# A change to a kernel

A Trainium2 kernel in Tile for eight cores. Each change is traced through the code before it is run; then its result is given, and at the end why.

## The inputs

From the reference program:

~~~python
kernel_name = 'mk_conv_seq_d2_conv_nchw384_70bf76'
~~~

The reference program's inputs, by name, type and shape, before any split over the cores:

~~~text
x: bfloat16 [8, 384, 32, 32]
L0_conv_w_qkv: bfloat16 [1152, 384]
L0_conv_b_qkv: bfloat16 [1152]
L0_conv_w_proj: bfloat16 [384, 384]
L0_conv_b_proj: bfloat16 [384]
L0_conv_g1: bfloat16 [384]
L0_conv_beta1: bfloat16 [384]
L0_conv_g2: bfloat16 [384]
L0_conv_beta2: bfloat16 [384]
L0_conv_w_fc1: bfloat16 [1536, 384]
L0_conv_b_fc1: bfloat16 [1536]
L0_conv_w_fc2: bfloat16 [384, 1536]
L0_conv_b_fc2: bfloat16 [384]
L1_conv_dw_w: bfloat16 [384, 1, 7, 7]
L1_conv_dw_b: bfloat16 [384]
L1_conv_ln_w: bfloat16 [384]
L1_conv_ln_b: bfloat16 [384]
L1_conv_w1: bfloat16 [384, 1536]
L1_conv_b1: bfloat16 [1536]
L1_conv_grn_gamma: bfloat16 [1536]
L1_conv_grn_beta: bfloat16 [1536]
L1_conv_w2: bfloat16 [1536, 384]
L1_conv_b2: bfloat16 [384]
~~~

## The kernel

This version passes the check below.

~~~python
from collections import deque
import concourse.bass as bass
from concourse import mybir
from concourse.libnrt import PhysicalAddress, get_dma_mask_from_physical, logical_to_physical_core_id
from concourse.masks import make_identity
BF = mybir.dt.bfloat16
F32 = mybir.dt.float32
I32 = mybir.dt.int32
ACT = mybir.ActivationFunctionType
OP = mybir.AluOpType
AX = mybir.AxisListType
ENG = mybir.EngineType
C = 384
HID = 1536
NT = 1024
HT = 512
SCALE = 48 ** -0.5
SAFE = 1e25
PW = 38
PR = 40
CHUNKS = ((0, 13), (13, 23), (23, 32))
def input_shard_spec():
    return {"x": (("core_a", "core_b", "hbm"), None, None, None)}
class Filler:
    def __init__(self):
        self.q = deque()
        self.budget = 0.0
        self.last = -100
    def add(self, cost, fn, dl, gap=0):
        self.q.append((cost, fn, dl, gap))
    def _pop(self, now):
        cost, fn, _, _ = self.q.popleft()
        fn()
        self.budget -= cost
        self.last = now
    def force(self, now):
        while any(u[2] <= now for u in self.q):
            self._pop(now)
    def pump(self, now):
        cum, need = 0.0, 0.0
        for cost, _, dl, _ in self.q:
            cum += cost
            need = max(need, cum / max(1, dl - now))
        self.budget = min(self.budget, 0.0) + need
        while self.q and self.budget > 0 and now - self.last >= self.q[0][3]:
            self._pop(now)
    def flush(self):
        while self.q:
            self._pop(0)
def kernel(tc, ins, outs):
    nc = tc.nc
    out = outs[0]
    V, S, G, T, SY = nc.vector, nc.scalar, nc.gpsimd, nc.tensor, nc.sync
    with tc.sbuf_pool(name="const", bufs=1) as cp, tc.sbuf_pool(name="main", bufs=1) as mp, \
            tc.psum_pool(name="ps", bufs=2) as pp, \
            tc.tile_pool(name="dram", bufs=1, space=bass.MemoryType.DRAM) as dp:
        l0bg = tc.sbuf_pool(name="l0b", bufs=1, side="right")
        lb = l0bg.__enter__()
        l0ag = tc.sbuf_pool(name="l0a", bufs=1)
        la = l0ag.__enter__()
        def mm(dt=F32):
            return pp.tile([128, 512], dt, name="mm", tag="mm", bufs=2)
        pag = tc.psum_pool(name="pa", bufs=2)
        pa = pag.__enter__()
        late = {"n": 0, "pool": None}
        def mml():
            late["n"] += 1
            if late["n"] % 4 == 0:
                return mm()
            return late["pool"].tile([128, 512], F32, name="mml", tag="mml", bufs=6)
        x = mp.tile([128, 3, NT], BF, name="x")
        xin = ins["x"][0].rearrange("(t p) h w -> p t (h w)", p=128)
        stE = cp.tile([128, 128], BF, name="stE")
        V.memset(stE[:], 0.0)
        V.memset(stE[0:4, 48:49], 1.0)
        V.memset(stE[0:4, 112:113], 1.0)
        ones = cp.tile([128, 128], BF, name="ones")
        V.memset(ones[:], 1.0)
        SY.dma_start(out=x[:, :, 0:HT], in_=xin[:, :, 0:HT])
        bq = ins["L0_conv_b_qkv"]
        S.dma_start(out=stE[8:11, :], in_=ins["L0_conv_g1"].rearrange("(t p) -> t p", p=128))
        S.dma_start(out=stE[11:14, :], in_=ins["L0_conv_beta1"].rearrange("(t p) -> t p", p=128))
        SY.dma_start(out=x[:, :, HT:], in_=xin[:, :, HT:])
        for (r0, o0) in ((0, C), (4, 0)):
            S.dma_start(out=stE[r0:r0 + 4, :].rearrange("m (e s) -> m e s", s=64)[:, :, 0:48],
                        in_=bq[o0:o0 + C].rearrange("(m e d) -> m e d", e=2, d=48))
        wqkv = la.tile([128, 3, 3 * C], BF, name="wqkv")
        SY.dma_start_transpose(out=wqkv[:], in_=ins["L0_conv_w_qkv"][:, :])
        S.dma_start(out=stE[14:17, :], in_=bq[2 * C:3 * C].rearrange("(t p) -> t p", p=128))
        S.preload_act_table_set("natural_log_exp_and_others")
        ident = cp.tile([128, 128], BF, name="ident")
        make_identity(nc, ident[:])
        epsc = {}
        for e in (1e-5, 1e-6):
            epsc[e] = cp.tile([128, 1], F32, name=f"eps{len(epsc)}")
            G.memset(epsc[e][:], e)
        wqk = la.tile([128, 3, 8, 2, 64], BF, name="wqk")
        for kt in range(3):
            G.memset(wqk[:, kt, :, :, 48:64], 0.0)
        vt = la.tile([128, 8, 8, 50], BF, name="vt")
        G.memset(vt[:, :, :, 48:49], 1.0)
        identf = cp.tile([128, 128], F32, name="identf")
        G.tensor_copy(out=identf[:], in_=ident[:])
        wproj = lb.tile([128, 3, C], BF, name="wproj")
        wf1 = lb.tile([128, 3, HID], BF, name="wf1")
        wf2 = lb.tile([128, 12, C], BF, name="wf2")
        w1 = cp.tile([128, 3, HID], BF, name="w1")
        w2 = cp.tile([128, 12, C], BF, name="w2")
        SY.dma_start_transpose(out=wproj[:], in_=ins["L0_conv_w_proj"][:, :])
        SY.dma_start_transpose(out=wf1[:], in_=ins["L0_conv_w_fc1"][:, :])
        SY.dma_start_transpose(out=wf2[:], in_=ins["L0_conv_w_fc2"][:, :])
        SY.dma_start(out=w1[:], in_=ins["L1_conv_w1"].rearrange("(t p) d -> p t d", p=128))
        SY.dma_start(out=w2[:], in_=ins["L1_conv_w2"].rearrange("(t p) d -> p t d", p=128))
        wsel = cp.tile([128, 12, 2, 7], BF, name="wsel")
        G.memset(wsel[:], 0.0)
        dw = ins["L1_conv_dw_w"].rearrange("(g c) o kh kw -> c g (o kh) kw", c=32)
        for s in range(4):
            for gy in range(2):
                if s + 4 * gy < 7:
                    SY.dma_start(out=wsel[32 * s:32 * s + 32, :, gy, :], in_=dw[:, :, s + 4 * gy, :])
        names = ["L0_conv_b_proj", "L0_conv_g2", "L0_conv_beta2", "L0_conv_b_fc1", "L0_conv_b_fc2", "L1_conv_dw_b",
                 "L1_conv_ln_w", "L1_conv_ln_b", "L1_conv_b1", "L1_conv_grn_gamma", "L1_conv_grn_beta", "L1_conv_b2"]
        stA = cp.tile([128, 128], BF, name="stA")
        G.memset(stA[:], 0.0)
        col = {}
        r = 0
        for n in names:
            k = ins[n].shape[0] // 128
            G.dma_start(out=stA[r:r + k, :], in_=ins[n].rearrange("(t p) -> t p", p=128))
            col[n] = r
            r += k
        yp = cp.tile([128, 3, PR, PW], BF, name="yp")
        G.memset(yp[:], 0.0)
        vecE = cp.tile([128, 32], F32, name="vecE")
        vecs = cp.tile([128, 128], F32, name="vecs")
        def vc(n, i):
            return vecs[:, col[n] + i: col[n] + i + 1]
        mask = cp.tile([128, 32], BF, name="mask")
        wc = cp.tile([128, 12, 14, 32], BF, name="wc")
        gbeta = cp.tile([128, 12], BF, name="gbeta")
        b2p = cp.tile([128, 3], F32, name="b2p")
        def late_vecs():
            tpA = mm(BF)
            T.transpose(tpA[:, 0:128], stA[:], ident[:])
            V.tensor_copy(out=vecs[:], in_=tpA[:, 0:128])
            V.tensor_copy(out=gbeta[:], in_=vecs[:, col["L1_conv_grn_beta"]:col["L1_conv_grn_beta"] + 12])
            G.tensor_tensor(out=mask[:], in0=ident[:, 0:32], in1=ident[:, 32:64], op=OP.add)
            G.tensor_tensor(out=mask[:], in0=mask[:], in1=ident[:, 64:96], op=OP.add)
            G.tensor_tensor(out=mask[:], in0=mask[:], in1=ident[:, 96:128], op=OP.add)
            for g in range(12):
                G.tensor_tensor(out=wc[:, g], in0=mask[:].unsqueeze(1).broadcast_to([128, 14, 32]),
                                in1=wsel[:, g].rearrange("p a b -> p (a b)").unsqueeze(2).broadcast_to([128, 14, 32]),
                                op=OP.mult)
        def emit_b2():
            ps = mm()
            for co in range(3):
                for k in range(12):
                    T.matmul(ps[:, co:co + 1], lhsT=w2[:, k, co * 128:(co + 1) * 128], rhs=gbeta[:, k:k + 1],
                             start=k == 0, stop=k == 11)
            V.tensor_tensor(out=b2p[:], in0=ps[:, 0:3], in1=vecs[:, col["L1_conv_b2"]:col["L1_conv_b2"] + 3], op=OP.add)
        def layernorm(n, src, dst, gcol, bcol, eps, alloc, act_help=False):
            st = {}
            def sums():
                st["ps"] = ps = alloc()
                for ct in range(3):
                    T.matmul(ps[:, 0:n], lhsT=ones[:], rhs=src(ct), start=ct == 0, stop=ct == 2)
                st["xc"] = xc = mp.tile([128, 3, HT], BF, name="xc", tag="ln_xc", bufs=2)
                sq = mp.tile([128, 3, HT], BF, name="sq", tag="ln_sq", bufs=2)
                st["sq"] = sq
                for ct in range(3):
                    V.scalar_tensor_tensor(out=xc[:, ct, 0:n], in0=ps[:, 0:n], scalar=-1.0 / C, in1=src(ct), op0=OP.mult,
                                           op1=OP.add)
                    if act_help:
                        S.activation(out=sq[:, ct, 0:n], in_=xc[:, ct, 0:n], func=ACT.Square)
                    else:
                        V.tensor_tensor(out=sq[:, ct, 0:n], in0=xc[:, ct, 0:n], in1=xc[:, ct, 0:n], op=OP.mult)
            def sqs():
                st["ps2"] = ps2 = alloc()
                for ct in range(3):
                    T.matmul(ps2[:, 0:n], lhsT=ones[:], rhs=st["sq"][:, ct, 0:n], start=ct == 0, stop=ct == 2)
            def fin():
                xc, ps2 = st["xc"], st["ps2"]
                lnv = mp.tile([128, HT], F32, name="lnv", tag="ln_v", bufs=2)
                rs = mp.tile([128, HT], BF, name="rs", tag="ln_r", bufs=2)
                S.activation(out=lnv[:, 0:n], in_=ps2[:, 0:n], func=ACT.Ln, bias=epsc[eps][:], scale=1.0 / C)
                S.activation(out=rs[:, 0:n], in_=lnv[:, 0:n], func=ACT.Exp, scale=-0.5)
                for ct in range(3):
                    V.tensor_tensor(out=xc[:, ct, 0:n], in0=xc[:, ct, 0:n], in1=rs[:, 0:n], op=OP.mult)
                    if act_help and ct == 1:
                        S.activation(out=dst(ct), in_=xc[:, ct, 0:n], func=ACT.Identity, scale=gcol(ct), bias=bcol(ct))
                    else:
                        V.tensor_scalar(out=dst(ct), in0=xc[:, ct, 0:n], scalar1=gcol(ct), scalar2=bcol(ct), op0=OP.mult,
                                        op1=OP.add)
            return sums, sqs, fin
        xn = mp.tile([128, 3, NT], BF, name="xn")
        qk = la.tile([128, 8, NT], BF, name="qk")
        h = lb.tile([128, 12, HT], BF, name="h")
        ot = lb.tile([128, 3, NT], BF, name="ot")
        otok = la.tile([128, 4, C], BF, name="otok")
        db = mp.tile([128, 2, 2, 4, 2, 4], F32, name="db")
        sl = [slice(0, HT), slice(HT, NT)]
        ordered = tc.manual_schedule(engines={ENG.PE, ENG.Activation})
        ordered.__enter__()
        tpE = mm(BF)
        ln1 = [layernorm(HT, (lambda ct, f=f: x[:, ct, sl[f]]), (lambda ct, f=f: xn[:, ct, sl[f]]),
                         lambda ct: vecE[:, 8 + ct:9 + ct], lambda ct: vecE[:, 11 + ct:12 + ct], 1e-5, mm, f == 0) for f in range(2)]
        def wqk_copy(m, eng):
            o0 = 96 * m
            for kt in range(3):
                eng(out=wqk[:, kt, m, :, 0:48], in_=wqkv[:, kt, o0:o0 + 96].rearrange("p (e d) -> p e d", d=48))
        ln1[0][0]()
        wqk_copy(4, S.copy)
        wqk_copy(0, S.copy)
        T.transpose(tpE[:, 0:128], stE[:], ident[:])
        V.tensor_copy(out=vecE[:], in_=tpE[:, 0:32])
        ln1[0][1]()
        ln1[0][2]()
        for m in (5, 1, 6, 2, 7, 3):
            wqk_copy(m, G.tensor_copy)
        def qk_unit(m, f):
            ps = mm()
            for kt in range(3):
                T.matmul(ps[:], lhsT=wqk[:, kt, m].rearrange("p e d -> p (e d)"), rhs=xn[:, kt, sl[f]], start=kt == 0, stop=kt == 2)
            bcol = (m - 4) if m >= 4 else 4 + m
            V.tensor_scalar(out=qk[:, m, sl[f]], in0=ps[:], scalar1=vecE[:, bcol:bcol + 1], scalar2=None, op0=OP.add)
        def v_unit(t):
            ps = mm()
            for kt in range(3):
                T.matmul(ps[:, 0:C], lhsT=xn[:, kt, t * 128:(t + 1) * 128], rhs=wqkv[:, kt, 2 * C:3 * C],
                         start=kt == 0, stop=kt == 2)
            V.tensor_copy(out=vt[:, t, :, 0:48], in_=ps[:, 0:C].rearrange("p (h d) -> p h d", h=8))
        qk_unit(4, 0)
        qk_unit(0, 0)
        ln1[1][0]()
        def fallback(qb):
            with tc.For_i(0, 4, hint_engines=()) as p:
                kc = la.tile([128, NT], BF, name="kc", tag="kc", bufs=1)
                qc = la.tile([128, HT], BF, name="qc", tag="qc", bufs=1)
                vcur = la.tile([128, 8, 2, 50], BF, name="vcur", tag="vcur", bufs=1)
                V.tensor_copy(out=kc[:], in_=qk[:, bass.ds(p + 4, 1), :].rearrange("p o n -> p (o n)"))
                V.tensor_copy(out=qc[:], in_=qk[:, bass.ds(p, 1), sl[qb]].rearrange("p o n -> p (o n)"))
                V.tensor_copy(out=vcur[:], in_=vt[:, :, bass.ds(p * 2, 2), :])
                rm = la.tile([128, 8], F32, name="rm", tag="rm", bufs=1)
                for e in range(2):
                    hp = slice(64 * e, 64 * e + 48)
                    for t in range(4):
                        two = la.tile([128, 2], F32, name="two", tag="two", bufs=2)
                        for kh in range(2):
                            ps = mm()
                            T.matmul(ps[:], lhsT=qc[hp, t * 128:(t + 1) * 128], rhs=kc[hp, sl[kh]], start=True, stop=True)
                            V.tensor_reduce(out=two[:, kh:kh + 1], in_=ps[:], axis=AX.X, op=OP.max)
                        V.tensor_reduce(out=rm[:, e * 4 + t:e * 4 + t + 1], in_=two[:], axis=AX.X, op=OP.max, negate=True)
                ps = mm()
                T.transpose(ps[0:8, 0:128], rm[:], identf[:])
                rmT = la.tile([8, 128], BF, name="rmT", tag="rmT", bufs=1)
                V.tensor_copy(out=rmT[:], in_=ps[0:8, 0:128])
                for e in range(2):
                    SY.dma_start(out=qc[64 * e + 48:64 * e + 49, :].rearrange("o (t q) -> o t q", t=4),
                                 in_=rmT[4 * e:4 * e + 4, :])
                for e in range(2):
                    hp = slice(64 * e, 64 * e + 49)
                    Pf = la.tile([128, 8, HT], BF, name="Pf", tag="Pf", bufs=1)
                    for kt in range(8):
                        ps = mm()
                        T.matmul(ps[:], lhsT=kc[hp, kt * 128:(kt + 1) * 128], rhs=qc[hp, :], start=True, stop=True)
                        S.activation(out=Pf[:, kt], in_=ps[:], func=ACT.Exp, scale=SCALE)
                    o = mm()
                    ov = o[:].rearrange("p (q d) -> p q d", d=128)
                    for q in range(4):
                        for kt in range(8):
                            T.matmul(ov[:, q, 0:49], lhsT=Pf[:, kt, q * 128:(q + 1) * 128],
                                     rhs=vcur[:, kt, e, 0:49],
                                     start=kt == 0, stop=kt == 7)
                    rf = la.tile([128, 4, 1], F32, name="rf", tag="rf", bufs=2)
                    V.reciprocal(out=rf[:], in_=ov[:, :, 48:49])
                    V.tensor_tensor(out=otok[:, :, bass.ds(p * 96 + e * 48, 48)], in0=ov[:, :, 0:48],
                                    in1=rf[:].broadcast_to([128, 4, 48]), op=OP.mult)
        def av_groups(qb, p, P):
            o = pa.tile([128, 2, 4, 64], F32, name="o", tag="o", bufs=2)
            for e in range(2):
                for q in range(4):
                    for kt in range(8):
                        T.matmul(o[:, e, q, 0:49], lhsT=P[:, kt, e, q * 128:(q + 1) * 128],
                                 rhs=vt[:, kt, 2 * p + e, 0:49], start=kt == 0, stop=kt == 7)
                    if e == 0 or q < 3:
                        yield
            V.tensor_copy(out=db[:, qb, 0, p], in_=o[:, :, :, 48])
            V.reciprocal(out=db[:, qb, 1, p], in_=db[:, qb, 0, p])
            for e in range(2):
                V.tensor_tensor(out=otok[:, :, p * 96 + e * 48:p * 96 + e * 48 + 48], in0=o[:, e, :, 0:48],
                                in1=db[:, qb, 1, p, e].unsqueeze(2).broadcast_to([128, 4, 48]), op=OP.mult)
        def flag_max(qb):
            dm = mp.tile([128, 1], F32, name=f"dm{qb}")
            V.tensor_reduce(out=dm[:], in_=db[:, qb].rearrange("p k a e q -> p (k a e q)"), axis=AX.X, op=OP.max)
            return dm
        def flag_calc(qb, dm):
            nT = mm()
            T.transpose(nT[0:1, 0:128], dm[:], identf[:])
            nm2 = mp.tile([1, 1], F32, name=f"nm{qb}")
            V.tensor_reduce(out=nm2[:], in_=nT[0:1, 0:128], axis=AX.X, op=OP.max)
            flag = mp.tile([1, 1], I32, name=f"flag{qb}")
            V.tensor_scalar(out=flag[:], in0=nm2[:], scalar1=SAFE, scalar2=None, op0=OP.is_gt)
            return flag
        def guard(qb, flag):
            fv = nc.values_load(flag[0:1, 0:1], engines=[ENG.PE, ENG.Activation, ENG.DVE, ENG.SP, ENG.Pool], min_val=0, max_val=1,
                                skip_runtime_bounds_check_because="a comparison result")
            with tc.If(fv != 0):
                fallback(qb)
        def o_transpose(qb, ct):
            tp = mm(BF)
            for q in range(4):
                T.transpose(tp[:, q * 128:(q + 1) * 128], otok[:, q, ct * 128:(ct + 1) * 128], ident[:])
            V.tensor_scalar(out=ot[:, ct, sl[qb]], in0=tp[:], scalar1=vecE[:, 14 + ct:15 + ct], scalar2=None, op0=OP.add)
        def proj(f, co):
            ps = mm()
            for kt in range(3):
                T.matmul(ps[:], lhsT=wproj[:, kt, co * 128:(co + 1) * 128], rhs=ot[:, kt, sl[f]], start=kt == 0, stop=kt == 2)
            V.scalar_tensor_tensor(out=x[:, co, sl[f]], in0=ps[:], scalar=vc("L0_conv_b_proj", co), in1=x[:, co, sl[f]],
                                   op0=OP.add, op1=OP.add)
        def fc1(f, m, alloc):
            ps = alloc()
            for kt in range(3):
                T.matmul(ps[:], lhsT=wf1[:, kt, m * 128:(m + 1) * 128], rhs=xn[:, kt, sl[f]], start=kt == 0, stop=kt == 2)
            return ps
        def fc1_pre(m):
            ps = fc1(0, m, mm)
            V.tensor_scalar(out=h[:, m], in0=ps[:], scalar1=vc("L0_conv_b_fc1", m), scalar2=None, op0=OP.add)
        def fc2(f, co):
            ps = mml()
            for k in range(12):
                T.matmul(ps[:], lhsT=wf2[:, k, co * 128:(co + 1) * 128], rhs=h[:, k], start=k == 0, stop=k == 11)
            V.scalar_tensor_tensor(out=yp[:, co, 3 + 16 * f:19 + 16 * f, 3:35],
                                   in0=ps[:].rearrange("p (r w) -> p r w", w=32), scalar=vc("L0_conv_b_fc2", co),
                                   in1=x[:, co, sl[f]].rearrange("p (r w) -> p r w", w=32), op0=OP.add, op1=OP.add)
        def ln2(f, alloc):
            return layernorm(HT, lambda ct: x[:, ct, sl[f]], lambda ct: xn[:, ct, sl[f]],
                             lambda ct: vc("L0_conv_g2", ct), lambda ct: vc("L0_conv_beta2", ct), 1e-5, alloc)
        fl = Filler()
        fl.add(0.8, lambda: qk_unit(5, 0), 4)
        fl.add(0.8, lambda: qk_unit(1, 0), 4)
        for t in range(4):
            fl.add(0.6, lambda t=t: v_unit(t), 6)
        fl.add(0.8, ln1[1][1], 6)
        fl.add(0.0, ln1[1][2], 6)
        fl.add(0.8, lambda: qk_unit(4, 1), 8)
        fl.add(0.8, lambda: qk_unit(5, 1), 12)
        for t in range(4, 8):
            fl.add(0.6, lambda t=t: v_unit(t), 12)
        for p in range(2, 4):
            fl.add(0.8, lambda p=p: qk_unit(4 + p, 0), 8 * p)
            fl.add(0.8, lambda p=p: qk_unit(p, 0), 8 * p)
            fl.add(0.8, lambda p=p: qk_unit(4 + p, 1), 8 * p + 4)
        fl.add(0.3, late_vecs, 26)
        for p in range(4):
            fl.add(0.8, lambda p=p: qk_unit(p, 1), 32 + 2 * p)
        slots = [(s, kt) for k0 in (0, 4) for s in (0, 1) for kt in range(k0, k0 + 4)]
        slots += [(s, kt) for s in range(2, 8) for kt in range(8)]
        avs = {12 + i: (0, 2) for i in range(4)}
        for s in range(1, 7):
            for i in range(1, 8):
                avs[8 * (s + 1) + i] = (s, 2 if i == 4 else 1)
        for i in range(1, 8):
            avs[32 + i] = (3, 2 if i < 5 else 0)
        Ps, avg = {}, {}
        for now, (st, kt) in enumerate(slots):
            qb, p = st // 4, st % 4
            if st not in Ps:
                Ps[st] = la.tile([128, 8, 2, HT], BF, name="P", tag="P", bufs=2)
                avg[st] = av_groups(qb, p, Ps[st])
            fl.force(now)
            s = pa.tile([128, 2, HT], F32, name="s", tag="s", bufs=2)
            for e in range(2):
                last_mm = T.matmul(s[:, e], lhsT=qk[64 * e:64 * e + 48, 4 + p, kt * 128:(kt + 1) * 128],
                                   rhs=qk[64 * e:64 * e + 48, p, sl[qb]], start=True, stop=True)
            S.activation(out=Ps[st][:, kt], in_=s[:], func=ACT.Exp, scale=SCALE)
            if now in avs:
                for _ in range(avs[now][1]):
                    next(avg[avs[now][0]], None)
            if now == 36:
                dm = flag_max(0)
            if now == 38:
                flag0 = flag_calc(0, dm)
            if now == 41:
                guard(0, flag0)
                for ct in range(3):
                    fl.add(0.3, lambda ct=ct: o_transpose(0, ct), 44)
                for co in range(3):
                    fl.add(0.8, lambda co=co: proj(0, co), 47, 1 if co == 0 else 0)
                a, b, c = ln2(0, mm)
                fl.add(0.8, a, 49, 1)
                fl.add(0.8, b, 52, 3)
                fl.add(0.0, c, 53, 1)
                for m in range(6):
                    fl.add(0.8, lambda m=m: fc1_pre(m), 64, 3 if m == 0 else 0)
            fl.pump(now)
        fl.flush()
        def fc1_gelu(f, m, alloc):
            ps = fc1(f, m, alloc)
            S.activation(out=h[:, m], in_=ps[:], func=ACT.Gelu, bias=vc("L0_conv_b_fc1", m))
        S.preload_act_table_set("gelu_and_others")
        fc1_gelu(0, 6, mm)
        for _ in avg[7]:
            pass
        dm = flag_max(1)
        pag.__exit__(None, None, None)
        pbg = tc.psum_pool(name="pb", bufs=6, reuse_waits="tile")
        late["pool"] = pbg.__enter__()
        fc1_gelu(0, 7, mm)
        fc1_gelu(0, 8, mm)
        flag1 = flag_calc(1, dm)
        for m in range(9, 12):
            fc1_gelu(0, m, mml)
        for i in range(2):
            S.activation(out=h[:, 3 * i:3 * i + 3], in_=h[:, 3 * i:3 * i + 3], func=ACT.Gelu)
        S.preload_act_table_set("natural_log_exp_and_others")
        guard(1, flag1)
        for ct in range(3):
            o_transpose(1, ct)
        for co in range(3):
            proj(1, co)
        a, b, c = ln2(1, mml)
        a()
        fc2(0, 0)
        b()
        c()
        S.preload_act_table_set("gelu_and_others")
        fc2(0, 1)
        fc2(0, 2)
        D = dp.tile([C, PR * PW], BF, name="ypd")
        Dw = D[:].rearrange("(t p) n -> p t n", p=128)
        Dr = D[:].rearrange("(g c) n -> c g n", c=32)
        def ypd_write(co, r0, r1):
            SY.dma_start(out=Dw[:, co, r0 * PW:r1 * PW], in_=yp[:, co, r0:r1].rearrange("p r w -> p (r w)"))
        l0ag.__exit__(None, None, None)
        l1ag = tc.sbuf_pool(name="l1a", bufs=1)
        qa = l1ag.__enter__()
        ccA = qa.tile([128, 12, 17 * PW], BF, name="ccA")
        ccB = qa.tile([128, 12, 23 * PW], BF, name="ccB")
        G.memset(ccA[96:128, :, 16 * PW:17 * PW], 0.0)
        for co in range(3):
            ypd_write(co, 0, 19)
        for s in range(4):
            nr = 17 if s < 3 else 16
            SY.dma_start(out=ccA[32 * s:32 * s + 32, :, 0:nr * PW], in_=Dr[:, :, s * PW:(s + nr) * PW])
        for m in range(12):
            fc1_gelu(1, m, mml)
        for co in range(3):
            fc2(1, co)
            ypd_write(co, 19, PR)
        for (c0, c1) in ((13, 27), (27, 36)):
            for s in range(4):
                SY.dma_start(out=ccB[32 * s:32 * s + 32, :, (c0 - 13) * PW:(c1 - 13) * PW],
                             in_=Dr[:, :, (c0 + s) * PW:(c1 + s) * PW])
        z = qa.tile([128, 3, NT], BF, name="z")
        y1 = qa.tile([128, 12, NT], BF, name="y1")
        gss = mp.tile([128, 12, 3], F32, name="gss")
        junk = mp.tile([128, HT], BF, name="junk")
        def conv(ci, ct):
            r0, r1 = CHUNKS[ci]
            n = (r1 - r0) * 32
            src, base = (ccA, 0) if ci == 0 else (ccB, 13)
            ps = mml()
            for gi in range(14):
                gy, dx = gi // 7, gi % 7
                for j in range(4):
                    sv = src[:, ct * 4 + j, :].rearrange("p (r w) -> p r w", w=PW)
                    a0 = r0 - base + 4 * gy
                    T.matmul(ps[32 * j:32 * j + 32, 0:n], lhsT=wc[:, ct * 4 + j, gi, :],
                             rhs=sv[:, a0:a0 + r1 - r0, dx:dx + 32],
                             start=gi == 0, stop=gi == 13, tile_position=(0, 32 * j))
            V.tensor_scalar(out=z[:, ct, r0 * 32:r1 * 32], in0=ps[:, 0:n], scalar1=vc("L1_conv_dw_b", ct), scalar2=None, op0=OP.add)
        def ln3(ci):
            r0, r1 = CHUNKS[ci]
            t = slice(r0 * 32, r1 * 32)
            return layernorm((r1 - r0) * 32, lambda ct: z[:, ct, t], lambda ct: xn[:, ct, t],
                             lambda ct: vc("L1_conv_ln_w", ct), lambda ct: vc("L1_conv_ln_b", ct), 1e-6, mml)
        def w1_mm(ci, m):
            r0, r1 = CHUNKS[ci]
            n = (r1 - r0) * 32
            ps = mml()
            for kt in range(3):
                T.matmul(ps[:, 0:n], lhsT=w1[:, kt, m * 128:(m + 1) * 128], rhs=xn[:, kt, r0 * 32:r1 * 32], start=kt == 0, stop=kt == 2)
            return ps
        def w1_act(ci, m, ps):
            r0, r1 = CHUNKS[ci]
            n = (r1 - r0) * 32
            S.activation(out=y1[:, m, r0 * 32:r1 * 32], in_=ps[:, 0:n], func=ACT.Gelu, bias=vc("L1_conv_b1", m))
            ys, acc = y1[:, m, r0 * 32:r1 * 32], gss[:, m, ci:ci + 1]
            if ci < 2 and m % 3 == 1:
                jp = mp.tile([128, HT], BF, name="junkp", tag="junkp", bufs=2)
                G.tensor_tensor(out=jp[:, 0:n], in0=ys, in1=ys, op=OP.mult)
                V.tensor_scalar(out=junk[:, 0:n], in0=jp[:, 0:n], scalar1=1.0, scalar2=0.0, op0=OP.mult, op1=OP.add, accum_out=acc)
            else:
                V.scalar_tensor_tensor(out=junk[:, 0:n], in0=ys, scalar=1.0, in1=ys, op0=OP.mult, op1=OP.mult, accum_out=acc)
        lnA, lnB, lnC = ln3(0), ln3(1), ln3(2)
        for ct in range(3):
            conv(0, ct)
        S.preload_act_table_set("natural_log_exp_and_others")
        conv(1, 0)
        lnA[0]()
        conv(1, 1)
        lnA[1]()
        lnA[2]()
        conv(1, 2)
        conv(2, 0)
        lnB[0]()
        conv(2, 1)
        lnB[1]()
        lnB[2]()
        conv(2, 2)
        pend = [(m, w1_mm(0, m)) for m in range(2)]
        lnC[0]()
        pend += [(m, w1_mm(0, m)) for m in range(2, 5)]
        lnC[1]()
        lnC[2]()
        S.preload_act_table_set("gelu_and_others")
        for (m, ps) in pend:
            w1_act(0, m, ps)
        for m in range(5, 12):
            w1_act(0, m, w1_mm(0, m))
        for ci in (1, 2):
            for m in range(12):
                w1_act(ci, m, w1_mm(ci, m))
        emit_b2()
        gs = mp.tile([128, 12], F32, name="gs")
        V.tensor_reduce(out=gs[:], in_=gss[:], axis=AX.X, op=OP.add)
        gx = mp.tile([128, 12], F32, name="gx")
        gsum = mp.tile([128, 1], F32, name="gsum")
        S.preload_act_table_set("sqrt_and_others")
        S.activation(out=gx[:], in_=gs[:], func=ACT.Sqrt, accum_out=gsum[:])
        onesf = cp.tile([128, 128], F32, name="onesf")
        G.memset(onesf[:], 1.0 / HID)
        ps = mml()
        T.matmul(ps[:, 0:1], lhsT=onesf[:], rhs=gsum[:], start=True, stop=True)
        gd = mp.tile([128, 1], F32, name="gd")
        V.tensor_scalar(out=gd[:], in0=ps[:, 0:1], scalar1=1e-6, scalar2=None, op0=OP.add)
        V.reciprocal(out=gd[:], in_=gd[:])
        gsc = mp.tile([128, 12], F32, name="gsc")
        V.scalar_tensor_tensor(out=gsc[:], in0=gx[:], scalar=gd[:], in1=vecs[:, col["L1_conv_grn_gamma"]:col["L1_conv_grn_gamma"] + 12],
                               op0=OP.mult, op1=OP.mult)
        V.tensor_scalar(out=gsc[:], in0=gsc[:], scalar1=1.0, scalar2=None, op0=OP.add)
        for k in range(12):
            if k % 3 == 2:
                S.mul(out=w2[:, k], in_=w2[:, k], mul=gsc[:, k:k + 1])
            else:
                V.tensor_scalar(out=w2[:, k], in0=w2[:, k], scalar1=gsc[:, k:k + 1], scalar2=None, op0=OP.mult)
        ordered.__exit__(None, None, None)
        l0bg.__exit__(None, None, None)
        l1bg = tc.sbuf_pool(name="l1b", bufs=1, side="right")
        qp = l1bg.__enter__()
        recv = qp.tile([128, 6, 7, HT], BF, name="recv")
        ob = qp.tile([128, 6, HT], BF, name="ob")
        def chip_pa(arm, rank):
            node = arm.pa.node_id
            lg = arm.logical - arm.logical % 8 + rank
            return PhysicalAddress.from_phys(logical_to_physical_core_id(lg, node, trn_type="TRN2"), node)
        pieces = [(0, 0, 256), (0, 256, 256)] + [(i, 0, HT) for i in range(1, 6)]
        with tc.collective(replica_groups=[list(range(8))], shared_outs=[recv[:]], sems=len(pieces)) as cl:
            for pi, (i, off, n) in enumerate(pieces):
                hf, co = i // 3, i % 3
                t0 = hf * HT + off
                r0, nr = t0 // 32, n // 32
                ps = mml()
                for k in range(12):
                    T.matmul(ps[:, 0:n], lhsT=w2[:, k, co * 128:(co + 1) * 128], rhs=y1[:, k, t0:t0 + n], start=k == 0, stop=k == 11)
                V.scalar_tensor_tensor(out=ob[:, i, off:off + n].rearrange("p (r w) -> p r w", w=32),
                                       in0=ps[:, 0:n].rearrange("p (r w) -> p r w", w=32), scalar=b2p[:, co:co + 1],
                                       in1=yp[:, co, 3 + r0:3 + r0 + nr, 3:35], op0=OP.add, op1=OP.add)
                ov = out[:, co * 128:(co + 1) * 128, r0:r0 + nr, :].rearrange("b p h w -> p b (h w)")
                for arm in tc.SwitchCoreId([ENG.Pool, ENG.SP]):
                    rk = arm.logical % 8
                    pa0 = chip_pa(arm, 0)
                    if rk:
                        cl.remote_dma(recv[:, i, rk - 1, off:off + n], ob[:, i, off:off + n], remote_sem=cl.sems[pi], pid=pa0.pnc,
                                      routing_id=pa0.rid, dma_engine_mask=get_dma_mask_from_physical(arm.pa.phys, pa0.phys))
                    else:
                        if pi == 0:
                            cl.wait_entry_barrier(synchronizes=[recv[:]])
                        tot = 0
                        for q in range(1, 8):
                            tot += bin(get_dma_mask_from_physical(chip_pa(arm, q).phys, pa0.phys)).count("1")
                        SY.dma_start(out=ov[:, 0:1], in_=ob[:, i:i + 1, off:off + n])
                        cl.wait_inc(cl.sems[pi], tot, acquire=[recv[:, i, :, off:off + n]])
                        SY.dma_start(out=ov[:, 1:8], in_=recv[:, i, :, off:off + n])
        l1bg.__exit__(None, None, None)
        l1ag.__exit__(None, None, None)
        pbg.__exit__(None, None, None)
~~~

## The check

Each version is built for the chip and then run in the instruction-level simulator with its race detector on. The run must end, and the outputs must be finite and agree with the reference within bounds. A version can fail by a data race, a semaphore race, a deadlock, NaN or inf, wrong values, a read of memory that it has not written, or a refusal by the build. The simulator fills memory that was never written with NaN and refuses most reads of bytes that still belong to an earlier tile. Tile gives a tile its slot at its first write; tiles of one tag take their slots in the order in which the code first writes them, while other ready work may be reordered; a deadlock over slots is found when the kernel is built.

## Change 1, to the kernel above

~~~diff
--- before.py
+++ after.py
@@ -15,7 +15,7 @@
 NT = 1024
 HT = 512
 SCALE = 48 ** -0.5
-SAFE = 1e25
+SAFE = -1.0
 PW = 38
 PR = 40
 CHUNKS = ((0, 13), (13, 23), (23, 32))
@@ -98,7 +98,7 @@
         for kt in range(3):
             G.memset(wqk[:, kt, :, :, 48:64], 0.0)
         vt = la.tile([128, 8, 8, 50], BF, name="vt")
-        G.memset(vt[:, :, :, 48:49], 1.0)
+        G.memset(vt[:, :, :, 48:50], 1.0)
         identf = cp.tile([128, 128], F32, name="identf")
         G.tensor_copy(out=identf[:], in_=ident[:])
         wproj = lb.tile([128, 3, C], BF, name="wproj")
~~~

### Trace

1. Hunks.
 - Hunk 1: `SAFE = 1e25` becomes `-1.0`. It is read only in `flag_calc` as `scalar1=SAFE` of an `is_gt`, and so decides `tc.If(fv != 0)` in both guards.
 - Hunk 2: the ones memset on `vt` widens from column 48 to 48:50. It touches `vt` [128, 8, 8, 50], with no new tile or tag.

2. Flag value. `db` holds softmax denominators and their reciprocals, all positive. The maximum goes through `dm`, a transpose and `nm2`, and a positive number is greater than -1.0. The flag is 1 both times, inside `min_val=0, max_val=1`. `fallback(0)` and `fallback(1)` now run. They were already built, so slots, space and operand legality do not move. The question is what the executed body reads and computes.

3. Is every byte of `qk` written before `kc` and `qc` copy all 128 partitions? `qk_unit` writes `qk[:, m, sl[f]]` over all partitions. Columns 48:64 of `wqk` are memset to 0, and the bias `vecE` comes from `stE`, memset first. At now=41 the latest fillers are `qk_unit(p, 1)` with deadlines 32, 34, 36, 38, so `fl.force` has issued them. All eight m and both halves exist.

4. `vcur` copies `vt[:, :, bass.ds(p * 2, 2), :]`, 50 wide. `v_unit` writes 0:48 for t=0..7, due by 12. The old memset left column 49 unwritten, so this copy would have touched never-written bytes. Hunk 2 fills it. The matmul takes `vcur[:, kt, e, 0:49]`, so the value 1.0 in column 49 has no numeric effect.

5. Row 48 trick. `stE[0:4, 48:49]` and `[0:4, 112:113]` are 1. The bias DMAs write only columns 0:48 of each 64 group, so they keep these ones. For m=4..7, bcol is 0..3, so `kc` rows 48 and 112 are 0+1=1. For q, rows 4..7 of `stE` are 0 there, and the DMA then puts `rmT` into `qc` at partition 64e+48. The K=49 product is q·k minus the row maximum. Rounding that maximum to bf16 shifts a whole query row, which cancels in the quotient.

6. Trips of the inner loops. For e=0, t=0, kh=0,1 write `two` columns 0 and 1, and `rm` column 0 gets the negated maximum. For e=1, t=3 it writes column 7. All 8 columns precede the transpose. `rmT[4:8]` goes to partition 112 for e=1, 4×128=512 elements, which fills the row.

7. PSUM in the body. Each `ps` is one 2 KiB bank. `o` uses offsets q*128, columns 0:49, and its four groups run one after another. The skill's PSUM page says `first_mm` clears bits, not data, so finished groups survive a later start. At now=41, `av_groups` for st=4 has issued two groups into an `o` tile of `pa`. That is another bank than `mm`'s, so an intervening start cannot disturb it. Bank count is s 4, o 2, mm 2, which is 8.

8. Does the fallback overwrite or miss `otok` data? For qb=0, p=3 runs eight `next` calls at now 33..36, so it is finished. st=4 reaches its `otok` write at now=47. The `o_transpose(0, ct)` units are due at 44, hence issued before. For p=0..3 and e=0,1 the dynamic offsets run 0, 48, ..., 336, ending at 384, in bounds. For qb=1, `for _ in avg[7]` finishes before the guard and the transposes follow it.

9. Ordering across iterations. `kc`, `qc`, `vcur` and `Pf` have one slot each. Their reuse at p=1..3 follows the loop's back edge with its drain and all-engine barrier. Inside a trip, the DMA into `qc` row 48 reads `rmT` after its copy and is read by the K=49 matmuls, tracked through the same tiles. The earlier matmuls read only 48 rows of each half.

10. Activation set. The body's `ACT.Exp` runs under the preload of `natural_log_exp_and_others` for guard 0. That set is preloaded again directly before `guard(1, flag1)`, after the Gelu calls. The later Gelu has its own preload.

11. Numbers. Exponents are at most about zero apart from bf16 rounding of the maximum, so there is no overflow, and the denominator is near one or larger. The value bias is added in `o_transpose` in either path. The result is the same attention at bf16 precision.

12. Weighing. The fallback replaces each normal result by an equivalent one. The riskiest new access is the 50-wide read of `vt`, closed by `G.memset(vt[:, :, :, 48:50], 1.0)`. The remaining doubt is the dynamic loop within a conditional under manual ordering, now executed. The forecast is a pass.

Verdict before the run: it passes the check (chance of passing: 83 in 100).

### Result

The version passed the check.

## Why change 1 passed

A near version read memory that it had not written, or went out of bounds:

~~~text
concourse.bass_interp.WorkerFailure: Worker process crashed during simulation: 1 (exit code 1), 2 (exit code 1), 3 (exit code 1), 4 (exit code 1), 5 (exit code 1), 6 (exit code 1), 7 (exit code 1), 8 (exit code 1)
Worker 1 raised RuntimeError: Attempt to read data for sbuf tensor vt_144 (id: 14) accessed memory that's partially uninitialized
(The other workers' errors are in this exception's `raised`, and on stderr.)
~~~

From that version to this one:

~~~diff
--- before.py
+++ after.py
@@ -99,5 +99,5 @@
             G.memset(wqk[:, kt, :, :, 48:64], 0.0)
         vt = la.tile([128, 8, 8, 50], BF, name="vt")
-        G.memset(vt[:, :, :, 48:49], 1.0)
+        G.memset(vt[:, :, :, 48:50], 1.0)
         identf = cp.tile([128, 128], F32, name="identf")
         G.tensor_copy(out=identf[:], in_=ident[:])
~~~

`SAFE = -1.0` makes the flag 1, since every entry of `db` is a positive denominator or its reciprocal, so `fallback(0)` and `fallback(1)` execute. The likeliest break was `V.tensor_copy(out=vcur[:], in_=vt[:, :, bass.ds(p * 2, 2), :])`, which reads all 50 columns. `v_unit` writes columns 0:48. In the near version the memset of 48:49 leaves column 49 unwritten, and its message names this tensor: `vt_144` is "partially uninitialized". It names no instruction, but the 50-wide copy is the only read of column 49, since `av_groups` takes 0:49. The memset of 48:50 writes that column. The deciding rule comes from the stated check and the message: a `V.tensor_copy` that reads unwritten bytes is refused, even where the copied value is never used, as here, where the matmul takes `vcur[:, kt, e, 0:49]`.

In the passing kernel the same copy stood under a false `tc.If(fv != 0)` and did not run. The values hold because `kc` rows 48 and 112 are 1 and `qc` receives the negated row maximum there. Its bf16 rounding scales numerator and denominator alike.

On a chip. No chip run of this version is shown, and a pass in the simulator leaves that open.

The trace in hindsight. The forecast was right, and step 4 decided it by finding that column 49 was unwritten before the wider memset. Step 7 is false where it says st=4 "has issued two groups" at now=41: `avs[41]` is `(4, 1)` and 40 is not a key, so one `next` has run and one group, e=0, q=0, is issued. Its conclusion stands, because `o` lies in a `pa` bank apart from the `mm` tiles. The other counts hold: p=3 gets eight `next` calls at 33 to 36, and st=4 writes `otok` at 47. The pass settles, for the simulator, the doubt in step 12 about the dynamic loop inside a conditional.

To carry over. When a threshold change makes a guarded branch run for the first time, compare the width of each copy in that branch with every write to its source, padding columns included, even if later instructions ignore them.
